# A change to a kernel

A Trainium2 kernel in raw Bass. Each change is traced through the code before it is run; then its result is given, and at the end why.

## The inputs

From the reference program:

~~~python
kernel_name = 'mk_audio_tower_d1_tok_audfeat768_r4_ad7947'
~~~

The reference program's inputs, by name, type and shape:

~~~text
x: float32 [32, 375, 192]
L0_tok_gamma: float32 [192]
L0_tok_beta: float32 [192]
L0_tok_w: float32 [192]
L0_tok_b: float32 [1]
L0_attn_w_qkv: float32 [192, 576]
L0_attn_b_qkv: float32 [576]
L0_attn_w_l: float32 [12, 12]
L0_attn_b_l: float32 [12]
L0_attn_w_w: float32 [12, 12]
L0_attn_b_w: float32 [12]
L0_attn_w_proj: float32 [192, 192]
L0_attn_b_proj: float32 [192]
L0_ffn_router_w: float32 [8, 192]
L0_ffn_Wg: float32 [8, 768, 192]
L0_ffn_Wu: float32 [8, 768, 192]
L0_ffn_Wd: float32 [8, 192, 768]
~~~

## The kernel

This version passes the check below. Parts that the changes do not touch are left out, as marked.

~~~python
import concourse.bass as bass
from concourse import mybir
from contextlib import ExitStack
F32 = mybir.dt.float32
F32R = mybir.dt.float32r
U32 = mybir.dt.uint32
I32 = mybir.dt.int32
ALU = mybir.AluOpType
ACT = mybir.ActivationFunctionType
AX = mybir.AxisListType
B, N, C = 32, 375, 192
KEEP = int(N * 0.7)
H, D = 12, 16
E, F = 8, 768
EPS = 1e-5
SCALE = D ** -0.5
TPP = 3
NP = N // TPP
XW = C + 2
GROUPS = 8
BG = B // GROUPS
STAT = BG * TPP
X_RING = 4
TILE = 88
SIZES = [TILE, TILE, KEEP - 2 * TILE]
CH = C // 2
ROWS = H * KEEP
RT = -(-ROWS // 128)
P_RING = 5
CA = 128
CB = C - CA
DUP = CA + 2 * CB
LAG_T, LAG_LO, LAG_AV, LAG_ACC = 3, 3, 4, 5
def rows_of(r):
    return min(128, ROWS - 128 * r)
def last_tile(h):
    return (KEEP * (h + 1) - 1) // 128
def last_head(r):
    return (128 * r + rows_of(r) - 1) // KEEP
# ... lines 40 to 43 left out
HEAD_PARTS = [(h, 0, h * D) for h in range(CA // D)] + \
    [(h, 1, h * D - CA + twice) for h in range(CA // D, H) for twice in (0, CB)]
W_LOADS = 9 + 8 + 3 * len(HEAD_PARTS) + 2
GH = 3
NG = H // GH
GW = GH * KEEP
BL_ROWS = (CB, CB + 32)
T = B * KEEP
REGION = -(-T // 128) * 128
TILES = (2 * T + E * 127) // 128
TILES += TILES % 2
SLOTS = -(-(E * REGION + (TILES + 2) * 128) // 128 ** 2) * 128 ** 2
HF = F // 2
BLANKS = SLOTS // 128 ** 2
def build(nc, x, gamma, beta, tok_w, tok_b, w_qkv, b_qkv, w_l, b_l, w_w, b_w, w_proj, b_proj,
          router_wT, WgT, WuT, WdT, out, xs, who, n_rows):
    outer = ExitStack()
    with outer:
        outer.enter_context(nc.allow_non_contiguous_dma(reason="biases and slot numbers"))
        def sem(name):
            return outer.enter_context(nc.semaphore(name))
        def alloc(ctx, name, shape, dt=F32):
            return ctx.enter_context(nc.sbuf_tensor(name, shape, dt))
        def sb(name, shape, dt=F32):
            return alloc(outer, name, shape, dt)
        bank = [outer.enter_context(nc.psum_tensor(f"bank{i}", [128, 512], F32)) for i in range(8)]
        ident = sb("ident", [128, 128])
        ones = sb("ones", [128, 128])
        upper = sb("upper", [TILE, TILE])
        iota8 = sb("iota8", [TILE, 3, E])
        valid = sb("valid", [TILE, 3, E])
        run = sb("run", [TILE, E])
        pair_e = sb("pair_e", [1, TILES // 2 + 1], I32)
        tile_at = sb("tile_at", [1, TILES + 2], I32)
        att = ExitStack()
        w_raw = alloc(att, "w_raw", [128, 2, 3 * C])
        wq = alloc(att, "wq", [128, 4, 2 * DUP + C], F32R)
        bqk = alloc(att, "bqk", [128, 4])
        bv = alloc(att, "bv", [TILE, C])
        wl = alloc(att, "wl", [128, 2, H])
        blr = alloc(att, "blr", [128, H])
        ww = alloc(att, "ww", [128, 2, H])
        bw = alloc(att, "bw", [128, 2])
        wp = alloc(att, "wp", [128, 2, C])
        bp = alloc(att, "bp", [TILE, C])
        rw = alloc(att, "rw", [CH, 2, E])
        half = alloc(att, "half", [TILE, 3])
        nobody = alloc(att, "nobody", [128, 128, 2], U32)
        blank = alloc(att, "blank", [128, DUP])
        idc = alloc(att, "idc", [TILE, 3])
        sel = ExitStack()
        xe = alloc(sel, "xe", [NP, B * TPP * XW])
        xe4 = xe[:].rearrange("p (b t w) -> p b t w", b=B, t=TPP)
        gw = alloc(sel, "gw", [NP, C])
        gtmp = alloc(sel, "gtmp", [NP, 2, C])
        c0 = alloc(sel, "c0", [NP, 1])
# ... lines 100 to 111 left out
        sc_wide = alloc(sel, "sc_wide", [NP, 2, TPP, NP])
        x_out = alloc(sel, "x_out", [NP, X_RING, TPP, XW])
        above = alloc(sel, "above", [NP, X_RING, TPP])
        equal = alloc(sel, "equal", [NP, X_RING, TPP])
        place = alloc(sel, "place", [NP, X_RING, TPP], U32)
        sel.close()
        x_in = alloc(att, "x_in", [TILE, 3, XW])
        hn = alloc(att, "hn", [TILE, 3, DUP])
        hnT = alloc(att, "hnT", [128, 3, KEEP], F32R)
        qs = alloc(att, "qs", [128, 2, KEEP])
        kT = alloc(att, "kT", [128, 2 * 4 * KEEP], F32R)
        v = alloc(att, "v", [TILE, 3, C])
        vb = alloc(att, "vb", [128, 2])
        qh = alloc(att, "qh", [128, 4, ROWS], F32R)
        vs = alloc(att, "vs", [TILE, 3, 2 * CA + 4 * CB], F32R)
        q_full = alloc(att, "q_full", [128, 2, 2, GW])
        nmax = alloc(att, "nmax", [128, RT])
        zsum = alloc(att, "zsum", [128, RT])
        rz = alloc(att, "rz", [128, RT])
        prob = alloc(att, "prob", [128, P_RING, 3 * TILE])
        p_hi = alloc(att, "p_hi", [TILE, 3, ROWS], F32R)
        p_lo = alloc(att, "p_lo", [TILE, 3, ROWS], F32R)
        oT = alloc(att, "oT", [128, 2, KEEP])
        x_res = alloc(att, "x_res", [TILE, 3, C])
        hres = alloc(att, "hres", [TILE, 3, C])
        n2 = alloc(att, "n2", [TILE, 3, C])
        n2T = alloc(att, "n2T", [CH, 2, KEEP])
        st2 = alloc(att, "st2", [TILE, 3, 6])
        mv2 = alloc(att, "mv2", [TILE, 3, 2])
        ve = alloc(att, "ve", [TILE, 3])
        ra = alloc(att, "ra", [TILE, 3])
        rb = alloc(att, "rb", [TILE, 3])
        lg = alloc(att, "lg", [TILE, 3, E])
        mx = alloc(att, "mx", [TILE, 3, 8])
        ix = alloc(att, "ix", [TILE, 3, 8], U32)
        ixf = alloc(att, "ixf", [TILE, 3, 2])
        oh = alloc(att, "oh", [TILE, 2, 3, E])
        ohs = alloc(att, "ohs", [TILE, 3, E])
        dl = alloc(att, "dl", [TILE, 3])
        ed = alloc(att, "ed", [TILE, 3])
        ed1 = alloc(att, "ed1", [TILE, 3])
        pos = alloc(att, "pos", [TILE, 3, E])
        posm = alloc(att, "posm", [TILE, 2, 3, E])
        slots = alloc(att, "slots", [TILE, 3, 2])
        slot_u = alloc(att, "slot_u", [TILE, 2, 3], U32)
        who_out = alloc(att, "who_out", [TILE, 2, 3, 2], U32)
        att.close()
        ffn = ExitStack()
        wg = alloc(ffn, "wg", [128, 3 * E * F], F32R)
        wu = alloc(ffn, "wu", [128, 3 * E * F], F32R)
        wd = alloc(ffn, "wd", [128, E * (F // 128) * C])
        who_all = alloc(ffn, "who_all", [128, TILES * 2], U32)
        from_row = alloc(ffn, "from_row", [128, 2], U32)
        to_row = alloc(ffn, "to_row", [128, 2], U32)
        xg = alloc(ffn, "xg", [128, 2, DUP])
        x_hi = alloc(ffn, "x_hi", [128, 2, 2, 128], F32R)
        x_lo = alloc(ffn, "x_lo", [128, 2, 2, 128], F32R)
        stage = alloc(ffn, "stage", [128, 2, 2, F])
        sg = stage[:, 0, 0, :]
        hh = stage[:, 1]
        hT = stage[:, 0, 1, :].rearrange("p (a q) -> p a q", q=128)
        yo = alloc(ffn, "yo", [128, 2, C])
        cnt = alloc(ffn, "cnt", [TILE, E])
        cnti = alloc(ffn, "cnti", [TILE, E], I32)
        cntf = alloc(ffn, "cntf", [TILE, E])
        jump = alloc(ffn, "jump", [TILE, E])
        upto = alloc(ffn, "upto", [TILE, E])
        tix = alloc(ffn, "tix", [1, TILES + 2])
        ge = alloc(ffn, "ge", [1, TILES + 2])
        te = alloc(ffn, "te", [1, TILES + 2])
        ta = alloc(ffn, "ta", [1, TILES + 2])
        trio = alloc(ffn, "trio", [1, TILES // 2 + 1])
        base8 = alloc(ffn, "base8", [TILE, E])
        ffn.close()
        dve_passed, pool_passed = sem("dve_passed"), sem("pool_passed")
        pool_c = sem("pool_c")
        consts_ready = sem("consts_ready")
        x_loaded = [sem(f"x_loaded{g}") for g in range(GROUPS)]
        tokp_loaded = sem("tokp_loaded")
        dve_prep = sem("dve_prep")
# ... lines 192 to 211 left out
        u_psum, acc_done = sem("u_psum"), sem("acc_done")
# ... lines 213 to 218 left out
        blank_ready = sem("blank_ready")
        ids_zeroed, ids_free = sem("ids_zeroed"), sem("ids_free")
        dve_post, dve_route, dve_slot = sem("dve_post"), sem("dve_route"), sem("dve_slot")
        h_stored, n_stored = sem("h_stored"), sem("n_stored")
        att_over = sem("att_over")
        wd_loaded = sem("wd_loaded")
        stage_loaded = [sem("gate_loaded"), sem("up_loaded")]
        stage_hi, split_done = sem("stage_hi"), [sem("gate_split"), sem("up_split")]
        x_hi_ready = sem("x_hi_ready")
        tab_ready = sem("tab_ready")
        dve_tab = sem("dve_tab")
        who_loaded = [sem(f"who_loaded{i}") for i in range(2)]
        index_ready = sem("index_ready")
        added = sem("added")
# ... lines 233 to 237 left out
        class Chain:
            def __init__(self, eng, signal, per):
                self.eng, self.sem, self.per, self.n, self.base = eng, signal, per, 0, 0
            def start(self, n):
                self.base, self.n = n * self.per, 0
            def mark(self, ins):
                self.n += 1
                ins.then_inc(self.sem, 1)
            def sync(self, apart=None):
                if apart is not None:
                    wait_apart(self.eng, self.sem, self.base + self.n, apart)
                else:
                    self.eng.wait_ge(self.sem, self.base + self.n)
            def link(self, ins):
                self.mark(ins)
                self.sync()
            def end(self):
                assert self.n == self.per, (self.n, self.per)
        def wait_apart(eng, signal, value, passed):
            eng.wait_ge(signal, value)
            eng.sem_inc(passed, 1)
        def wait(eng, signal, value):
            if not isinstance(value, int) or value > 0:
                eng.wait_ge(signal, value)
        def batches(eng, body):
            body(0, False, True, True)
            with eng.Fori(1, B - 1) as b:
                body(b, True, True, True)
            body(B - 1, True, True, False)
            body(B, True, False, False)
        def batches_ahead(eng, body):
            body(0, False, True, True, True)
            with eng.Fori(1, B - 2) as b:
                body(b, True, True, True, True)
            body(B - 2, True, True, True, False)
            body(B - 1, True, True, False, False)
            body(B, True, False, False, False)
# ... lines 275 to 282 left out
        def tok_rows(b, t):
            return bass.ds(b * KEEP + TILE * t, SIZES[t])
        PROJ, N2T, ROUTE, POS = 7, 14, 16, 21
        HN, HNT, QQ, KK, VV, VB = 0, 1, 3, 5, 9, 12
        def lagging(b, r, lag, prev, this):
            if r >= lag:
                return [(b, r - lag)] if this else []
            return [(b - 1, r - lag + RT)] if prev else []
        def group_slot(g):
            return (max(last_tile(GH * g + GH - 1) + 1, QQ + 6) + 1) % RT
        def lagging_heads(b, r, lag, prev, this):
            return [(bb, h, j) for j in range(2) for bb, q in lagging(b, r, lag + j, prev, this)
                    for h in range(H) if last_tile(h) == q]
        @block.sync
        def _(sp):
# ... lines 298 to 326 left out
            def load_x(b):
                sp.dma_start(x_in[:, 0:2, :], xs[bass.ds(b * N, 2 * TILE), :].rearrange("(t p) w -> p t w", p=TILE)).then_inc(x_in_loaded, 16)
                sp.dma_start(x_in[0:SIZES[2], 2, :], xs[bass.ds(b * N + 2 * TILE, SIZES[2]), :]).then_inc(x_in_loaded, 16)
            def load_res(b):
                sp.dma_start(x_res[:, 0:2, :], xs[bass.ds(b * N, 2 * TILE), 0:C].rearrange("(t p) w -> p t w", p=TILE)).then_inc(x_res_loaded, 16)
                sp.dma_start(x_res[0:SIZES[2], 2, :], xs[bass.ds(b * N + 2 * TILE, SIZES[2]), 0:C]).then_inc(x_res_loaded, 16)
            def store(b):
# ... lines 334 to 337 left out
                for c, src in ((slice(0, C), slice(0, C)), (slice(C, DUP), slice(CA, C))):
                    sp.dma_start(n_rows[bass.ds(b * KEEP, 2 * TILE), c].rearrange("(t p) w -> p t w", p=TILE), n2[:, 0:2, src]).then_inc(n_stored, 16)
                    sp.dma_start(n_rows[tok_rows(b, 2), c], n2[0:SIZES[2], 2, src]).then_inc(n_stored, 16)
            for s in range(X_RING):
                sp.wait_ge(scattered[s], 16 * TPP * (B // X_RING))
            load_x(0)
            sp.wait_ge(hn_ready, 1)
            load_x(1)
            def body(b, prev, this, nxt, nxt2):
                if nxt2:
                    sp.wait_ge(hn_ready, b + 2)
                    load_x(b + 2)
                if prev:
                    store(b - 1)
                if this:
                    load_res(b)
            batches_ahead(sp, body)
            sp.wait_ge(att_over, 4)
            sp.wait_ge(n_stored, 64 * B + 64)
            sp.wait_ge(h_stored, 32 * B + 32)
            def load_expert(e, k):
                for dst, c, rows in ((stage[:, k, 0, :], 0, CA), (stage[0:CB, k, 1, :], CA, CB), (stage[CB:CA, k, 1, :], CA, CB)):
                    sp.dma_start(dst, (WgT, WuT)[k][c:c + rows, bass.ds(e * F, F)]).then_inc(stage_loaded[k], 16)
            for k in range(2):
                load_expert(0, k)
            sp.dma_start(wd[:], WdT).then_inc(wd_loaded, 16)
            with sp.Fori(1, E) as e:
                for k in range(2):
                    sp.wait_ge(split_done[k], e)
                    load_expert(e, k)
            sp.wait_ge(tab_ready, 1)
            sp.wait_ge(ids_sent, 16 * 6 * B)
            def load_who(i, s, n):
                at = sp.value_load(tile_at[0:1, bass.ds(i, 1)], min_val=0, max_val=SLOTS - 128)
                if not isinstance(n, int):
                    sp.wait_ge(who_loaded[s], 16 * n)
                sp.dma_start(who_all[:, bass.ds(2 * i, 2)], who[bass.ds(at, 128), :]).then_inc(who_loaded[s], 16)
# ... lines 375 to 381 left out
        def _(pool):
            for dst, src in ((gtmp[:, 0], gamma), (gtmp[:, 1], beta), (gw[:], tok_w), (tb[:], tok_b)):
                pool.dma_start(dst, src.partition_broadcast(NP)).then_inc(tokp_loaded, 16)
            ch = Chain(pool, pool_c, 0)
            ch.link(pool.memset(ident[:], 0.0))
# ... lines 387 to 497 left out
            def body(b, prev, this, nxt, nxt2):
                if this:
                    v_lo(b)
                if nxt:
                    pool.wait_ge(qs_ready, b + 2)
                    q_scaled(b + 1, 0)
                    q_scaled(b + 1, 1)
                if prev:
                    normalize(b - 1)
                if nxt:
                    q_scaled(b + 1, 2)
                if this:
                    residual(b)
                if nxt:
                    q_scaled(b + 1, 3)
                if nxt2:
                    hn_make(b + 2)
                if prev:
                    send_ids(b - 1)
                    pool.wait_ge(ids_sent, 16 * 6 * b)
                    pool.sem_inc(ids_free, 1)
            hn_make(0)
            hn_make(1)
            pool.wait_ge(ids_zeroed, 16 * (BLANKS + 2))
            pool.sem_inc(ids_free, 1)
            pool.wait_ge(w_loaded, 16 * W_LOADS)
# ... lines 524 to 529 left out
            pool.wait_ge(att_over, 4)
            ch.link(pool.iota(tix[:], pattern=[[1, TILES + 2]], base=0, channel_multiplier=0,
                              allow_small_or_imprecise_dtypes=True))
            ch.link(pool.iota(base8[:], pattern=[[REGION, E]], base=0, channel_multiplier=0,
                              allow_small_or_imprecise_dtypes=True))
            pool.sem_inc(prep_ready, 1)
            def gather(i, s, n):
                pool.wait_ge(who_loaded[s], 16 * n + 16)
                wait(pool, xgT_psum, i - 1)
                pool.tensor_copy(from_row[:, s:s + 1], who_all[:, bass.ds(2 * i, 1)]).then_inc(index_ready, 1)
            def gather_go(i, s, n):
                pool.indirect_dma_start(out=xg[:, s, :], out_offset=None, in_=n_rows,
                                        in_offset=bass.IndirectOffsetOnAxis(ap=from_row[:, s:s + 1], axis=0)).then_inc(xg_loaded[s], 16)
            def add(i, s):
                wait(pool, added, 16 * i)
                pool.tensor_copy(to_row[:, s:s + 1], who_all[:, bass.ds(2 * i, 1)]).then_inc(index_ready, 1)
            def add_go(i, s):
                pool.indirect_dma_start(out=out, out_offset=bass.IndirectOffsetOnAxis(ap=to_row[:, s:s + 1], axis=0),
                                        in_=yo[:, s, :], in_offset=None, compute_op=ALU.add).then_inc(added, 16)
            def step(i, s, n):
                gather(i, s, n)
# ... lines 551 to 570 left out
        def _(act):
# ... lines 572 to 588 left out
            def hnT_out(b):
                act.wait_ge(hnT_psum, b + 1)
                for j in range(2):
                    ins = nc.scalar.activation(hnT[:, 2 * j, :], bank[6 + j][:, 0:KEEP], ACT.Copy)
                ins.then_inc(hnT_hi, 1)
# ... lines 594 to 617 left out
            def q_hi(b, g):
                k = b * NG + g
                for j in range(2):
                    act.wait_ge(q_full_ready, 2 * k + j + 1)
                    nc.scalar.activation(qh[:, 2 * j, g * GW:(g + 1) * GW], q_full[:, g % 2, j, :], ACT.Copy).then_inc(qh_hi, 1)
            def exp_out(b, r):
# ... lines 624 to 626 left out
                nc.scalar.activation(prob[0:n, r % P_RING, 0:KEEP], bank[r % 2][0:n, 0:KEEP], ACT.Exp,
                                     bias=nmax[0:n, r:r + 1], accum_out=zsum[0:n, r:r + 1]).then_inc(exp_done, 1)
            def p_hi_out(b, r):
                n = rows_of(r)
                act.wait_ge(t_psum, b * RT + r + 1)
                nc.scalar.activation(p_hi[:, :, 128 * r:128 * r + n],
                                     bank[2 + r % 2][0:TILE, 0:384].rearrange("p (t q) -> p t q", t=3)[:, :, 0:n],
                                     ACT.Copy).then_inc(p_hi_ready, 1)
            def v_hi_a(b):
                act.wait_ge(v_ready, b + 1)
                wait(act, u_psum, b * 2 * H - 1)
                nc.scalar.activation(vs[:, :, 0:CA], v[:, :, 0:CA], ACT.Copy).then_inc(vhi_ready, 1)
            def v_hi_b(b):
                wait(act, u_psum, b * 2 * H)
                nc.scalar.activation(vs[:, :, 2 * CA:2 * CA + CB], v[:, :, CA:C], ACT.Copy)
                nc.scalar.activation(vs[:, :, 2 * CA + 2 * CB:2 * CA + 3 * CB], v[:, :, CA:C], ACT.Copy).then_inc(vhi_ready, 1)
            def soft2(b):
                act.wait_ge(dl_ready, b + 1)
                nc.scalar.activation(ed[:], dl[:], ACT.Exp).then_inc(ed_ready, 1)
            def body(b, prev, this, nxt):
                for r in range(RT):
                    if nxt and r == HNT + 1:
                        hnT_out(b + 1)
                    if nxt and r == QQ + 1:
                        q_out(b + 1)
                    if nxt and r == KK + 1:
                        k_out(b + 1)
                    if prev and r == N2T + 1:
                        n2T_out(b - 1)
                    if prev and r == ROUTE + 4:
                        soft2(b - 1)
                    for bb, q in lagging(b, r, LAG_T, prev, this):
                        p_hi_out(bb, q)
                    if this:
                        exp_out(b, r)
                    for bb, q in lagging(b, r, 1, prev, this):
                        row_scale(bb, q)
                    if this and r == LAG_AV:
                        v_hi_a(b)
                    if this and r == LAG_AV + 1:
                        v_hi_b(b)
                    for g in range(NG):
                        if group_slot(g) == r and g < NG - 1 and nxt:
                            act.wait_ge(s_psum, b * RT + last_tile(GH * g + GH - 1) + 1)
                            q_hi(b + 1, g)
                        if group_slot(g) == r and g == NG - 1 and this and prev:
                            act.wait_ge(s_psum, b * RT)
                            q_hi(b, g)
            act.wait_ge(w_loaded, 16 * W_LOADS)
# ... lines 676 to 683 left out
            for row in BL_ROWS:
                ins = nc.scalar.activation(qh[row:row + 1, 3, :].rearrange("p (h n) -> p h n", h=H),
                                           blr[row:row + 1, :].unsqueeze(2).to_broadcast([1, H, KEEP]), ACT.Copy)
            ins.then_inc(bl_hi, 1)
            for g in range(NG):
                q_hi(0, g)
            batches(act, body)
            act.wait_ge(n2T_ready, B)
            act.sem_inc(att_over, 1)
            act.wait_ge(att_over, 4)
            with act.Fori(0, E) as e:
                for k, w in enumerate((wg, wu)):
                    act.wait_ge(stage_loaded[k], 48 * e + 48)
                    for j in range(2):
                        ins = nc.scalar.activation(w[:, bass.ds(e * F + 2 * j * E * F, F)], stage[:, k, j, :], ACT.Copy)
                    ins.then_inc(stage_hi, 1)
            def x_hi_out(i, s):
                act.wait_ge(xgT_psum, i + 1)
                wait(act, gu_psum, 2 * i - 2)
                nc.scalar.activation(x_hi[:, s], bank[6][:, 0:256].rearrange("p (j q) -> p j q", j=2), ACT.Copy).then_inc(x_hi_ready, 1)
            def gate(i, k):
                act.wait_ge(gu_psum, 2 * i + k + 1)
                wait(act, hh_ready, 2 * i + k - 1)
                nc.scalar.activation(sg[:, k * HF:(k + 1) * HF], bank[2 * k][:, 0:HF], ACT.Silu).then_inc(silu_done, 1)
            def hT_out(i):
                act.wait_ge(hT_psum, i + 1)
                wait(act, y_psum, i)
                for k in range(2):
                    ins = nc.scalar.activation(hT[:, 3 * k:3 * k + 3, :], bank[4 + k][:, 0:384].rearrange("p (a q) -> p a q", a=3),
                                               ACT.Copy)
                ins.then_inc(hT_ready, 1)
            def pair(n, first, last):
                for s in range(2):
                    i = 2 * n + s
# ... lines 718 to 730 left out
        def _(pe):
# ... lines 732 to 749 left out
            HN_PRODUCTS = ((0, 0), (0, 1), (1, 0), (2, 2), (3, 2))
# ... lines 751 to 771 left out
            def scores(b, r):
                n = rows_of(r)
                if r == 0:
                    pe.wait_ge(kT_ready, b + 1)
                pe.wait_ge(qh_lo, 2 * (b * NG + last_head(r) // GH + 1))
                wait(pe, exp_done, b * RT + before(r, 2))
                products = ((0, 0), (1, 0), (0, 1), (2, 2), (3, 3))
                for i, (q, k) in enumerate(products):
                    ins = pe.matmul(bank[r % 2][0:n, 0:KEEP], qh[:, q, 128 * r:128 * r + n],
                                    kT[:, bass.ds((b & 1) * 4 * KEEP + k * KEEP, KEEP)], start=(i == 0), stop=(i == len(products) - 1))
                ins.then_inc(s_psum, 1)
# ... lines 783 to 822 left out
                        ins = pe.matmul(bank[6][0:n, E * t:E * t + E], n2T[:, k, TILE * t:TILE * t + n], rw[:, k, :], start=(k == 0), stop=(k == 1))
                ins.then_inc(router_psum, 1)
            def pos_in(b):
                pe.wait_ge(oh_ready, b + 1)
                pe.matmul(bank[7][0:TILE, 0:3 * E], upper[:], ohs[:].rearrange("p t e -> p (t e)"), start=True, stop=True)
                pe.matmul(bank[7][0:TILE, 3 * E:6 * E], ones[0:TILE, 0:TILE], ohs[:].rearrange("p t e -> p (t e)"), start=True, stop=True).then_inc(pos_psum, 1)
            def body(b, prev, this, nxt):
                for r in range(RT):
                    if this:
                        scores(b, r)
                    for bb, q in lagging(b, r, LAG_T, prev, this):
                        turn(bb, q)
                    for bb, h, j in lagging_heads(b, r, LAG_AV, prev, this):
                        av(bb, h, j)
                    if nxt and r == HNT:
                        hnT_in(b + 1)
                    if nxt and r == QQ:
                        pe.wait_ge(hnT_ready, b + 2)
                        qk_in(b + 1, 0, q_psum)
                    if nxt and r == KK:
                        pe.wait_ge(qs_ready, b + 2)
                        qk_in(b + 1, 1, k_psum)
                    if prev and r == PROJ:
                        if nxt:
                            pe.wait_ge(kT_ready, b + 2)
                        proj(b - 1)
                    if nxt and r == VV:
                        if prev:
                            pe.wait_ge(hres_ready, b)
                        else:
                            pe.wait_ge(kT_ready, b + 2)
                        v_in(b + 1)
                    if nxt and r == VB:
                        vb_in(b + 1)
                    if prev and r == N2T:
                        if nxt:
                            pe.wait_ge(vb_ready, b + 2)
                        n2T_in(b - 1)
                    if prev and r == ROUTE:
                        route_in(b - 1)
                    if prev and r == POS:
                        pos_in(b - 1)
# ... lines 865 to 876 left out
            pe.wait_ge(bl_ready, 1)
            batches(pe, body)
            pe.wait_ge(pos_psum, B)
            pe.sem_inc(att_over, 1)
            pe.wait_ge(att_over, 4)
            pe.wait_ge(tab_ready, 1)
            for k in range(2):
                pe.wait_ge(split_done[k], E)
            pe.wait_ge(wd_loaded, 16)
            def x_turn(i, s, n):
                pe.wait_ge(xg_loaded[s], 16 * n + 16)
                wait(pe, x_lo_ready, i)
                for j in range(2):
                    ins = pe.transpose(bank[6][:, 128 * j:128 * j + 128], xg[:, s, j * CA:(j + 1) * CA], ident[:])
                ins.then_inc(xgT_psum, 1)
            def gate_up(i, s, k, at):
                pe.wait_ge(x_lo_ready, i + 1)
                wait(pe, hh_ready, 2 * i + k - 1)
                products = ((x_hi[:, s, 0], 0), (x_lo[:, s, 0], 0), (x_hi[:, s, 0], 1), (x_hi[:, s, 1], 2), (x_lo[:, s, 1], 2))
                for c, w in enumerate((wg, wu)):
# ... lines 897 to 900 left out
            def h_turn(i, s):
                pe.wait_ge(hh_ready, 2 * i + 2)
                wait(pe, hT_ready, i)
                for c in range(F // 128):
                    ins = pe.transpose(bank[4 + c // 3][:, 128 * (c % 3):128 * (c % 3) + 128], hh[:, s, 128 * c:128 * c + 128], ident[:])
                ins.then_inc(hT_psum, 1)
# ... lines 907 to 936 left out
        def _(dve):
# ... lines 938 to 1010 left out
            def q_lo(b, g):
                k = b * NG + g
                at = slice(g * GW, (g + 1) * GW)
                dve.wait_ge(qh_hi, 2 * k + 1)
                dve.tensor_tensor(qh[:, 1, at], q_full[:, g % 2, 0, :], qh[:, 0, at].bitcast(F32), ALU.subtract).then_inc(qh_lo, 1)
                dve.wait_ge(qh_hi, 2 * k + 2)
                dve.tensor_tensor(qh[0:CB, 3, at], q_full[0:CB, g % 2, 1, :], qh[0:CB, 2, at].bitcast(F32), ALU.subtract).then_inc(qh_lo, 1)
# ... lines 1018 to 1038 left out
            def row_max(b, r):
                n = rows_of(r)
                dve.wait_ge(s_psum, b * RT + r + 1)
                dve.tensor_reduce(nmax[0:n, r:r + 1], bank[r % 2][0:n, 0:KEEP], AX.X, ALU.max, negate=True).then_inc(max_done, 1)
# ... lines 1043 to 1132 left out
            def slot_pick(b):
                c = slot_c
                c.link(dve.tensor_tensor(posm[:], oh[:], pos[:].unsqueeze(1).to_broadcast([TILE, 2, 3, E]), ALU.mult))
                c.link(dve.tensor_reduce(slots[:].rearrange("p t k -> p k t"), posm[:], AX.X, ALU.add))
                dve.tensor_copy(slot_u[:], slots[:].rearrange("p t k -> p k t"))
                c.link(dve.tensor_copy(who_out[:, :, :, 0], idc[:].unsqueeze(1).to_broadcast([TILE, 2, 3])))
                dve.tensor_scalar(idc[:], idc[:], float(KEEP), None, ALU.add).then_inc(slots_ready, 1)
                c.end()
            def body(b, prev, this, nxt):
                for r in range(RT):
                    if this:
                        row_max(b, r)
                    for bb, q in lagging(b, r, 1, prev, this):
                        row_recip(bb, q)
                    for bb, q in lagging(b, r, LAG_LO, prev, this):
                        p_lo_out(bb, q)
                    for bb, h, j in lagging_heads(b, r, LAG_ACC, prev, this):
                        accumulate(bb, h, j)
                    if nxt and r == HNT + 1:
                        hnT_lo(b + 1)
                    if nxt and r == KK + 1:
                        k_lo(b + 1)
                    for g in range(NG):
                        if group_slot(g) + 1 == r and g < NG - 1 and nxt:
                            q_lo(b + 1, g)
                        if group_slot(g) + 1 == r and g == NG - 1 and this and prev:
                            q_lo(b, g)
                    if prev and r == PROJ + 1:
                        hres_out(b - 1)
                    if prev and r == PROJ + 2:
                        norm_out(b - 1)
                    if nxt and r == VV + 1:
                        v_out(b + 1)
                    if nxt and r == VB + 1:
                        vb_out(b + 1)
                    if prev and r == ROUTE + 1:
                        route_out(b - 1)
                    if prev and r == ROUTE + 2:
                        route_rank(b - 1)
                    if prev and r == ROUTE + 4:
                        route_hot(b - 1)
                    if prev and r == ROUTE + 5:
                        route_weights(b - 1)
                    if prev and r == POS + 1:
                        slot_out(b - 1)
                    if prev and r == POS + 2:
                        slot_pick(b - 1)
            dve.tensor_scalar(bqk[:, 0:2], bqk[:, 0:2], SCALE, None, ALU.mult).then_inc(bq_ready, 1)
            dve.wait_ge(w_hi_ready, 1)
            for j in range(2):
# ... lines 1183 to 1190 left out
            low = BL_ROWS[1]
            dve.tensor_tensor(qh[low:low + 1, 3, :].rearrange("p (h n) -> p h n", h=H),
                              blr[low:low + 1, :].unsqueeze(2).to_broadcast([1, H, KEEP]),
                              qh[low:low + 1, 3, :].bitcast(F32).rearrange("p (h n) -> p h n", h=H), ALU.subtract).then_inc(bl_ready, 1)
            for g in range(NG):
                q_lo(0, g)
            batches(dve, body)
            dve.wait_ge(slots_ready, B)
            dve.sem_inc(att_over, 1)
            dve.wait_ge(att_over, 4)
            dve.wait_ge(prep_ready, 2)
            tb_c = Chain(dve, dve_tab, 0)
            L = tb_c.link
            L(dve.tensor_tensor(cnt[:], run[:], base8[:], ALU.subtract))
            L(dve.tensor_scalar(cnti[:], cnt[:], 127.0, None, ALU.add))
            L(dve.tensor_scalar(cnti[:], cnti[:], 7, None, ALU.logical_shift_right))
# ... lines 1207 to 1219 left out
            L(dve.tensor_scalar(ta[:], tix[:], 128.0, None, ALU.mult))
            for e in range(E):
                L(dve.tensor_scalar(ge[:], tix[:], upto[0:1, e:e + 1], None, ALU.is_ge))
                L(dve.scalar_tensor_tensor(out=ta[:], in0=ge[:], scalar=jump[0:1, e:e + 1], in1=ta[:], op0=ALU.mult, op1=ALU.add))
            L(dve.tensor_copy(tile_at[:], ta[:]))
            dve.sem_inc(tab_ready, 1)
            with dve.Fori(0, E) as e:
                for k, w in enumerate((wg, wu)):
                    dve.wait_ge(stage_hi, 2 * e + k + 1)
                    dve.tensor_tensor(w[:, bass.ds(e * F + E * F, F)], stage[:, k, 0, :], w[:, bass.ds(e * F, F)].bitcast(F32), ALU.subtract)
                    last = w[CB:CA, bass.ds(e * F + 2 * E * F, F)]
                    dve.tensor_tensor(last, stage[CB:CA, k, 1, :], last.bitcast(F32), ALU.subtract).then_inc(split_done[k], 1)
            def x_lo_out(i, s):
                dve.wait_ge(x_hi_ready, i + 1)
                dve.tensor_tensor(x_lo[:, s], bank[6][:, 0:256].rearrange("p (j q) -> p j q", j=2), x_hi[:, s].bitcast(F32),
                                  ALU.subtract).then_inc(x_lo_ready, 1)
            def mult(i, s, k):
                dve.wait_ge(silu_done, 2 * i + k + 1)
                wait(dve, hT_psum, i - 1)
                dve.tensor_tensor(hh[:, s, k * HF:(k + 1) * HF], sg[:, k * HF:(k + 1) * HF], bank[2 * k + 1][:, 0:HF], ALU.mult).then_inc(hh_ready, 1)
            def y_out(i, s, n):
                dve.wait_ge(y_psum, i + 1)
                dve.wait_ge(who_loaded[s], 16 * n + 16)
                wait(dve, added, 16 * i - 16)
                dve.tensor_scalar(yo[:, s, :], bank[7][:, 0:C], who_all[:, bass.ds(2 * i + 1, 1)].bitcast(F32), None, ALU.mult).then_inc(y_ready, 1)
            def pair(n, first, last):
                for s in range(2):
                    i = 2 * n + s
# ... lines 1248 to 1260 left out
def kernel(x, L0_tok_gamma, L0_tok_beta, L0_tok_w, L0_tok_b, L0_attn_w_qkv, L0_attn_b_qkv, L0_attn_w_l,
           L0_attn_b_l, L0_attn_w_w, L0_attn_b_w, L0_attn_w_proj, L0_attn_b_proj, L0_ffn_router_w,
           L0_ffn_Wg, L0_ffn_Wu, L0_ffn_Wd):
    import numpy as np
    import concourse.bacc as bacc
    from concourse.bass_utils import run_bass_kernel_spmd
    def up(w):
        return np.ascontiguousarray(np.asarray(w).reshape(E * F, C).T)
    down = np.ascontiguousarray(np.transpose(np.asarray(L0_ffn_Wd).reshape(E, C, F // 128, 128), (3, 0, 2, 1))).reshape(128, -1)
    arrays = {
        "x": x, "gamma": L0_tok_gamma, "beta": L0_tok_beta, "tok_w": L0_tok_w, "tok_b": L0_tok_b,
        "w_qkv": L0_attn_w_qkv, "b_qkv": L0_attn_b_qkv, "w_l": L0_attn_w_l, "b_l": L0_attn_b_l,
        "w_w": L0_attn_w_w, "b_w": L0_attn_b_w, "w_proj": L0_attn_w_proj, "b_proj": L0_attn_b_proj,
        "router_wT": np.ascontiguousarray(np.asarray(L0_ffn_router_w).T),
# ... lines 1275 to 1278 left out
    ins = [nc.dram_tensor(name, a.shape, mybir.dt.from_np(a.dtype), kind="ExternalInput").ap() for name, a in arrays.items()]
    out = nc.dram_tensor("out", (T + 128, C), F32, kind="ExternalOutput").ap()
    xs = nc.dram_tensor("xs", (B * N, XW), F32, kind="Internal").ap()
    who = nc.dram_tensor("who", (SLOTS, 2), U32, kind="Internal").ap()
    n_rows = nc.dram_tensor("n_rows", (T + 128, DUP), F32, kind="Internal").ap()
# ... lines 1284 to 1287 left out
~~~

## The check

Each version is built for the chip and then run in the instruction-level simulator with its race detector on. The run must end, and the outputs must be finite and agree with the reference within bounds. A version can fail by a data race, a semaphore race, a deadlock, NaN or inf, wrong values, a read of memory that it has not written, or a refusal by the build. The simulator fills memory that was never written with NaN and refuses most reads of bytes that still belong to an earlier tile.

## Change 1, to the kernel above

~~~diff
--- before.py
+++ after.py
@@ -54,6 +54,7 @@
 TILES += TILES % 2
 SLOTS = -(-(E * REGION + (TILES + 2) * 128) // 128 ** 2) * 128 ** 2
 HF = F // 2
+EARLY = 2
 BLANKS = SLOTS // 128 ** 2
 def build(nc, x, gamma, beta, tok_w, tok_b, w_qkv, b_qkv, w_l, b_l, w_w, b_w, w_proj, b_proj,
           router_wT, WgT, WuT, WdT, out, xs, who, n_rows):
@@ -75,22 +76,6 @@
         run = sb("run", [TILE, E])
         pair_e = sb("pair_e", [1, TILES // 2 + 1], I32)
         tile_at = sb("tile_at", [1, TILES + 2], I32)
-        att = ExitStack()
-        w_raw = alloc(att, "w_raw", [128, 2, 3 * C])
-        wq = alloc(att, "wq", [128, 4, 2 * DUP + C], F32R)
-        bqk = alloc(att, "bqk", [128, 4])
-        bv = alloc(att, "bv", [TILE, C])
-        wl = alloc(att, "wl", [128, 2, H])
-        blr = alloc(att, "blr", [128, H])
-        ww = alloc(att, "ww", [128, 2, H])
-        bw = alloc(att, "bw", [128, 2])
-        wp = alloc(att, "wp", [128, 2, C])
-        bp = alloc(att, "bp", [TILE, C])
-        rw = alloc(att, "rw", [CH, 2, E])
-        half = alloc(att, "half", [TILE, 3])
-        nobody = alloc(att, "nobody", [128, 128, 2], U32)
-        blank = alloc(att, "blank", [128, DUP])
-        idc = alloc(att, "idc", [TILE, 3])
         sel = ExitStack()
         xe = alloc(sel, "xe", [NP, B * TPP * XW])
         xe4 = xe[:].rearrange("p (b t w) -> p b t w", b=B, t=TPP)
@@ -115,22 +100,38 @@
         equal = alloc(sel, "equal", [NP, X_RING, TPP])
         place = alloc(sel, "place", [NP, X_RING, TPP], U32)
         sel.close()
+        att = ExitStack()
+        p_hi = alloc(att, "p_hi", [TILE, 3, ROWS], F32R)
+        p_lo = alloc(att, "p_lo", [TILE, 3, ROWS], F32R)
+        qh = alloc(att, "qh", [128, 4, ROWS], F32R)
+        kT = alloc(att, "kT", [128, 2 * 4 * KEEP], F32R)
+        q_full = alloc(att, "q_full", [128, 2, 2, GW])
+        w_raw = alloc(att, "w_raw", [128, 2, 3 * C])
+        wq = alloc(att, "wq", [128, 4, 2 * DUP + C], F32R)
+        vs = alloc(att, "vs", [TILE, 3, 2 * CA + 4 * CB], F32R)
+        prob = alloc(att, "prob", [128, P_RING, 3 * TILE])
+        hnT = alloc(att, "hnT", [128, 3, KEEP], F32R)
+        hn = alloc(att, "hn", [TILE, 3, DUP])
         x_in = alloc(att, "x_in", [TILE, 3, XW])
-        hn = alloc(att, "hn", [TILE, 3, DUP])
-        hnT = alloc(att, "hnT", [128, 3, KEEP], F32R)
+        v = alloc(att, "v", [TILE, 3, C])
         qs = alloc(att, "qs", [128, 2, KEEP])
-        kT = alloc(att, "kT", [128, 2 * 4 * KEEP], F32R)
-        v = alloc(att, "v", [TILE, 3, C])
+        nobody = alloc(att, "nobody", [128, 128, 2], U32)
+        blank = alloc(att, "blank", [128, DUP])
+        bv = alloc(att, "bv", [TILE, C])
+        bqk = alloc(att, "bqk", [128, 4])
+        wl = alloc(att, "wl", [128, 2, H])
+        blr = alloc(att, "blr", [128, H])
+        ww = alloc(att, "ww", [128, 2, H])
+        bw = alloc(att, "bw", [128, 2])
+        wp = alloc(att, "wp", [128, 2, C])
+        bp = alloc(att, "bp", [TILE, C])
+        rw = alloc(att, "rw", [CH, 2, E])
+        half = alloc(att, "half", [TILE, 3])
+        idc = alloc(att, "idc", [TILE, 3])
         vb = alloc(att, "vb", [128, 2])
-        qh = alloc(att, "qh", [128, 4, ROWS], F32R)
-        vs = alloc(att, "vs", [TILE, 3, 2 * CA + 4 * CB], F32R)
-        q_full = alloc(att, "q_full", [128, 2, 2, GW])
         nmax = alloc(att, "nmax", [128, RT])
         zsum = alloc(att, "zsum", [128, RT])
         rz = alloc(att, "rz", [128, RT])
-        prob = alloc(att, "prob", [128, P_RING, 3 * TILE])
-        p_hi = alloc(att, "p_hi", [TILE, 3, ROWS], F32R)
-        p_lo = alloc(att, "p_lo", [TILE, 3, ROWS], F32R)
         oT = alloc(att, "oT", [128, 2, KEEP])
         x_res = alloc(att, "x_res", [TILE, 3, C])
         hres = alloc(att, "hres", [TILE, 3, C])
@@ -166,10 +167,8 @@
         xg = alloc(ffn, "xg", [128, 2, DUP])
         x_hi = alloc(ffn, "x_hi", [128, 2, 2, 128], F32R)
         x_lo = alloc(ffn, "x_lo", [128, 2, 2, 128], F32R)
-        stage = alloc(ffn, "stage", [128, 2, 2, F])
-        sg = stage[:, 0, 0, :]
-        hh = stage[:, 1]
-        hT = stage[:, 0, 1, :].rearrange("p (a q) -> p a q", q=128)
+        sg = alloc(ffn, "sg", [128, F])
+        hT = alloc(ffn, "hT", [128, F // 128, 128])
         yo = alloc(ffn, "yo", [128, 2, C])
         cnt = alloc(ffn, "cnt", [TILE, E])
         cnti = alloc(ffn, "cnti", [TILE, E], I32)
@@ -182,6 +181,9 @@
         ta = alloc(ffn, "ta", [1, TILES + 2])
         trio = alloc(ffn, "trio", [1, TILES // 2 + 1])
         base8 = alloc(ffn, "base8", [TILE, E])
+        hh = alloc(ffn, "hh", [128, 2, F])
+        w3 = [w[:].rearrange("p (j e f) -> p j e f", j=3, e=E) for w in (wg, wu)]
+        raw3 = [w.bitcast(F32) for w in w3]
         ffn.close()
         dve_passed, pool_passed = sem("dve_passed"), sem("pool_passed")
         pool_c = sem("pool_c")
@@ -222,8 +224,9 @@
         h_stored, n_stored = sem("h_stored"), sem("n_stored")
         att_over = sem("att_over")
         wd_loaded = sem("wd_loaded")
-        stage_loaded = [sem("gate_loaded"), sem("up_loaded")]
-        stage_hi, split_done = sem("stage_hi"), [sem("gate_split"), sem("up_split")]
+        raw_loaded = [[sem(f"{name}_loaded{e}") for e in range(E)] for name in ("gate", "up")]
+        first_hi, rest_hi, both_hi = sem("first_hi"), [sem("gate_rest_hi"), sem("up_rest_hi")], sem("both_hi")
+        first_split, rest_split = sem("first_split"), [sem("gate_rest_split"), sem("up_rest_split")]
         x_hi_ready = sem("x_hi_ready")
         tab_ready = sem("tab_ready")
         dve_tab = sem("dve_tab")
@@ -259,12 +262,12 @@
         def wait(eng, signal, value):
             if not isinstance(value, int) or value > 0:
                 eng.wait_ge(signal, value)
-        def batches(eng, body):
+        def batches(eng, body, between=None):
             body(0, False, True, True)
             with eng.Fori(1, B - 1) as b:
                 body(b, True, True, True)
             body(B - 1, True, True, False)
-            body(B, True, False, False)
+            body(B, True, False, False, between)
         def batches_ahead(eng, body):
             body(0, False, True, True, True)
             with eng.Fori(1, B - 2) as b:
@@ -355,16 +358,6 @@
             sp.wait_ge(att_over, 4)
             sp.wait_ge(n_stored, 64 * B + 64)
             sp.wait_ge(h_stored, 32 * B + 32)
-            def load_expert(e, k):
-                for dst, c, rows in ((stage[:, k, 0, :], 0, CA), (stage[0:CB, k, 1, :], CA, CB), (stage[CB:CA, k, 1, :], CA, CB)):
-                    sp.dma_start(dst, (WgT, WuT)[k][c:c + rows, bass.ds(e * F, F)]).then_inc(stage_loaded[k], 16)
-            for k in range(2):
-                load_expert(0, k)
-            sp.dma_start(wd[:], WdT).then_inc(wd_loaded, 16)
-            with sp.Fori(1, E) as e:
-                for k in range(2):
-                    sp.wait_ge(split_done[k], e)
-                    load_expert(e, k)
             sp.wait_ge(tab_ready, 1)
             sp.wait_ge(ids_sent, 16 * 6 * B)
             def load_who(i, s, n):
@@ -533,6 +526,12 @@
             ch.link(pool.iota(base8[:], pattern=[[REGION, E]], base=0, channel_multiplier=0,
                               allow_small_or_imprecise_dtypes=True))
             pool.sem_inc(prep_ready, 1)
+            for e in range(E):
+                for k in range(2):
+                    pool.wait_ge(raw_loaded[k][e], 16)
+                    pool.tensor_copy(w3[k][0:CB, 2, e, :], raw3[k][0:CB, 2, e, :]).then_inc(both_hi, 1)
+                pool.wait_ge(rest_hi[1], e + 1)
+                pool.tensor_tensor(w3[1][CB:CA, 2, e, :], raw3[1][CB:CA, 2, e, :], hh[CB:CA, 1, :], ALU.subtract).then_inc(rest_split[1], 1)
             def gather(i, s, n):
                 pool.wait_ge(who_loaded[s], 16 * n + 16)
                 wait(pool, xgT_psum, i - 1)
@@ -643,8 +642,10 @@
             def soft2(b):
                 act.wait_ge(dl_ready, b + 1)
                 nc.scalar.activation(ed[:], dl[:], ACT.Exp).then_inc(ed_ready, 1)
-            def body(b, prev, this, nxt):
+            def body(b, prev, this, nxt, heads_over=None):
                 for r in range(RT):
+                    if heads_over is not None and r == LAG_AV + 1:
+                        heads_over()
                     if nxt and r == HNT + 1:
                         hnT_out(b + 1)
                     if nxt and r == QQ + 1:
@@ -687,16 +688,26 @@
             ins.then_inc(bl_hi, 1)
             for g in range(NG):
                 q_hi(0, g)
-            batches(act, body)
+            def load_weights():
+                act.wait_ge(u_psum, 2 * H * B)
+                act.wait_ge(ids_zeroed, 16 * (BLANKS + 2))
+                for e in range(E):
+                    for k in range(2):
+                        src = (WgT, WuT)[k][:, e * 2 * F:(e + 1) * 2 * F].rearrange("p (j f) -> p j f", j=2)
+                        nc.scalar.dma_start(raw3[k][:, 1:3, e, :], src).then_inc(raw_loaded[k][e], 16)
+                nc.scalar.dma_start(wd[:], WdT).then_inc(wd_loaded, 16)
+            batches(act, body, load_weights)
             act.wait_ge(n2T_ready, B)
             act.sem_inc(att_over, 1)
+            for e in range(E):
+                for k in range(2):
+                    act.wait_ge(raw_loaded[k][e], 16)
+                    nc.scalar.activation(w3[k][:, 0, e, :], raw3[k][:, 1, e, :], ACT.Copy).then_inc(first_hi, 1)
+                    wait(act, rest_split[k], e)
+                    nc.scalar.activation(hh[CB:CA, k, :].bitcast(F32R), raw3[k][CB:CA, 2, e, :], ACT.Copy).then_inc(rest_hi[k], 1)
             act.wait_ge(att_over, 4)
-            with act.Fori(0, E) as e:
-                for k, w in enumerate((wg, wu)):
-                    act.wait_ge(stage_loaded[k], 48 * e + 48)
-                    for j in range(2):
-                        ins = nc.scalar.activation(w[:, bass.ds(e * F + 2 * j * E * F, F)], stage[:, k, j, :], ACT.Copy)
-                    ins.then_inc(stage_hi, 1)
+            for k in range(2):
+                act.wait_ge(rest_split[k], E)
             def x_hi_out(i, s):
                 act.wait_ge(xgT_psum, i + 1)
                 wait(act, gu_psum, 2 * i - 2)
@@ -826,7 +837,7 @@
                 pe.wait_ge(oh_ready, b + 1)
                 pe.matmul(bank[7][0:TILE, 0:3 * E], upper[:], ohs[:].rearrange("p t e -> p (t e)"), start=True, stop=True)
                 pe.matmul(bank[7][0:TILE, 3 * E:6 * E], ones[0:TILE, 0:TILE], ohs[:].rearrange("p t e -> p (t e)"), start=True, stop=True).then_inc(pos_psum, 1)
-            def body(b, prev, this, nxt):
+            def body(b, prev, this, nxt, heads_over=None):
                 for r in range(RT):
                     if this:
                         scores(b, r)
@@ -880,8 +891,10 @@
             pe.sem_inc(att_over, 1)
             pe.wait_ge(att_over, 4)
             pe.wait_ge(tab_ready, 1)
+            pe.wait_ge(first_split, 2 * E)
+            pe.wait_ge(both_hi, 2 * E)
             for k in range(2):
-                pe.wait_ge(split_done[k], E)
+                pe.wait_ge(rest_split[k], E)
             pe.wait_ge(wd_loaded, 16)
             def x_turn(i, s, n):
                 pe.wait_ge(xg_loaded[s], 16 * n + 16)
@@ -1138,7 +1151,7 @@
                 c.link(dve.tensor_copy(who_out[:, :, :, 0], idc[:].unsqueeze(1).to_broadcast([TILE, 2, 3])))
                 dve.tensor_scalar(idc[:], idc[:], float(KEEP), None, ALU.add).then_inc(slots_ready, 1)
                 c.end()
-            def body(b, prev, this, nxt):
+            def body(b, prev, this, nxt, heads_over=None):
                 for r in range(RT):
                     if this:
                         row_max(b, r)
@@ -1194,9 +1207,17 @@
                               qh[low:low + 1, 3, :].bitcast(F32).rearrange("p (h n) -> p h n", h=H), ALU.subtract).then_inc(bl_ready, 1)
             for g in range(NG):
                 q_lo(0, g)
+            def split(e):
+                for k in range(2):
+                    dve.wait_ge(first_hi, 2 * e + k + 1)
+                    dve.tensor_tensor(w3[k][:, 1, e, :], raw3[k][:, 1, e, :], raw3[k][:, 0, e, :], ALU.subtract).then_inc(first_split, 1)
+                dve.wait_ge(rest_hi[0], e + 1)
+                dve.tensor_tensor(w3[0][CB:CA, 2, e, :], raw3[0][CB:CA, 2, e, :], hh[CB:CA, 0, :], ALU.subtract).then_inc(rest_split[0], 1)
             batches(dve, body)
             dve.wait_ge(slots_ready, B)
             dve.sem_inc(att_over, 1)
+            for e in range(EARLY):
+                split(e)
             dve.wait_ge(att_over, 4)
             dve.wait_ge(prep_ready, 2)
             tb_c = Chain(dve, dve_tab, 0)
@@ -1223,12 +1244,8 @@
                 L(dve.scalar_tensor_tensor(out=ta[:], in0=ge[:], scalar=jump[0:1, e:e + 1], in1=ta[:], op0=ALU.mult, op1=ALU.add))
             L(dve.tensor_copy(tile_at[:], ta[:]))
             dve.sem_inc(tab_ready, 1)
-            with dve.Fori(0, E) as e:
-                for k, w in enumerate((wg, wu)):
-                    dve.wait_ge(stage_hi, 2 * e + k + 1)
-                    dve.tensor_tensor(w[:, bass.ds(e * F + E * F, F)], stage[:, k, 0, :], w[:, bass.ds(e * F, F)].bitcast(F32), ALU.subtract)
-                    last = w[CB:CA, bass.ds(e * F + 2 * E * F, F)]
-                    dve.tensor_tensor(last, stage[CB:CA, k, 1, :], last.bitcast(F32), ALU.subtract).then_inc(split_done[k], 1)
+            for e in range(EARLY, E):
+                split(e)
             def x_lo_out(i, s):
                 dve.wait_ge(x_hi_ready, i + 1)
                 dve.tensor_tensor(x_lo[:, s], bank[6][:, 0:256].rearrange("p (j q) -> p j q", j=2), x_hi[:, s].bitcast(F32),
@@ -1265,7 +1282,9 @@
     import concourse.bacc as bacc
     from concourse.bass_utils import run_bass_kernel_spmd
     def up(w):
-        return np.ascontiguousarray(np.asarray(w).reshape(E * F, C).T)
+        rows = np.asarray(w).reshape(E, F, C).transpose(2, 0, 1)
+        last = rows[CA:C]
+        return np.stack([rows[0:CA], np.concatenate([last, last])], axis=2).reshape(128, -1)
     down = np.ascontiguousarray(np.transpose(np.asarray(L0_ffn_Wd).reshape(E, C, F // 128, 128), (3, 0, 2, 1))).reshape(128, -1)
     arrays = {
         "x": x, "gamma": L0_tok_gamma, "beta": L0_tok_beta, "tok_w": L0_tok_w, "tok_b": L0_tok_b,
~~~

### Trace

1. The hunks, in order:
- `EARLY = 2` is added.
- The small `att` buffers leave their place below `sel`. `att` now opens after `sel.close()`, with `p_hi, p_lo, qh, kT, q_full` first.
- `stage` becomes `sg` and `hT`, with `hh` allocated last. `w3`/`raw3` are views of `wg`/`wu`.
- Semaphores `stage_*` and `split_done` become `raw_loaded[k][e]`, `first_hi`, `rest_hi`, `both_hi`, `first_split` and `rest_split`.
- `batches` gains `between`, and the act, pe and dve bodies gain `heads_over`.
- SP loses `load_expert` and the `wd` load.
- Pool gains rounding copies and the up-half subtraction.
- ACT issues the weight loads inside the tail body, then converts before its own `att_over` wait.
- PE waits on the new counts.
- DVE gains `split(e)`, two calls of it before `att_over`.
- The host `up` now yields `[128, E*2*F]`.

2. Constants: KEEP = 262, ROWS = 3144, GW = 786, RT = 25, DUP = 256, T = 8384. TILES = 17784 // 128 = 138, already even. Outer buffers: 512+512+352+96+96+32+280+560 = 2440 B per partition.

3. Does the space still fit? Relative to the end of the outer buffers, `ffn` has `wg` 0..73728, `wu` ..147456, `wd` ..184320, `who_all` ..185424, the row indices ..185440, `xg` ..187488, `x_hi` ..189536, `x_lo` ..191584, `sg` ..194656, `hT` ..197728, `yo` ..199264. Five 32 B tables reach 199424, four 560 B rows 201664, `trio` 201944, `base8` 201976, `hh` 208120. With 2440 that is 210560 B, against about 208 KiB usable in the Trainium skill's SBUF page. The removed `stage` was 12288 B and its replacements are 3072+3072+6144 = 12288 B, so the total is unchanged.

4. The `att` map: `p_hi` 0..37728, `p_lo` ..75456, `qh` ..125760, `kT` ..134144, `q_full` ..146720, `w_raw` ..151328, `wq` ..162592, `vs` ..168736, `prob` ..174016, `hnT` ..177160, `hn` ..180232, `x_in` ..182560, `v` ..184864, `qs` ..186960, `nobody` and `blank` ..189008, the biases and `wp`, `bp` ..192344, then `rw, half, idc, vb` ..192440, the statistics ..192740, `oT` ..194836, `x_res` ..197140, `hres` ..199444, `n2` ..201748, `n2T` ..203844. `st2`..`rb` end at 203976, `lg, mx, ix, ixf` at 204288, `oh` 204480, `ohs` 204576, `dl` 204588, `ed` 204600, `ed1` 204612, `pos` 204708, `posm` 204900, `slots` and `slot_u` 204948, `who_out` 204996.

5. Do early weights touch live `sel` data? `w_raw` starts at 146720, while the printed `sel` buffers begin with `xe` of 74496 B and add `sc_wide` 3000 and `x_out` 9312. Lines 100 to 111 are left out, so the end of `sel` cannot be formed. The `qh` bias-row writes follow lines 676 to 683, also left out. No finding rests here.

6. Do the early DMAs overwrite live attention data? They fill `raw3[k][:,1:3]`: gate 24576..73728, up 98304..147456, and `wd` 147456..184320. These cover `p_hi`, `p_lo`, `qh`, `kT`, `q_full`, `w_raw` through `x_in`, and part of `v`. `act.wait_ge(u_psum, 2 * H * B)` asks for 24*32 = 768 increments, the last heads' products. Those consume the probabilities and `vs`; the `scores` matmuls, which read the queries and keys, come earlier on PE, and `v` fed `vs` earlier. The late `proj` weights lie at 190040 and above. For the printed accesses the count closes this.

7. Are the layouts consistent? `up` stacks two `[128,E,F]` arrays on axis 2, giving `[128,E,2,F]`. The slice `e*2F:(e+1)*2F` is split as `(j f)`, matching destination `[:,1:3,e,:]`. Plane 0 becomes hi, plane 1 raw minus hi, and plane 2 holds rounded rows 0..63 and the residue in rows 64..127, the old arrangement. `up` duplicates `last`, supplying rows 64..127. Pool touches SBUF only, and `CB:CA` starts at partition 64 for both inputs.

8. Can the new waits cycle? ACT adds 1 to `att_over`, then at e=1 waits `rest_split[1] >= 1`, given by Pool after `att_over` reaches 4. Pool needs `rest_hi[1] >= 1`, given at e=0. DVE's `split(0)` and `split(1)` need `first_hi` 2 and 4 and `rest_hi[0]` 1 and 2. DVE increments `att_over` before `split(0)`, so the four arrivals do not depend on it. At e=2 ACT needs `rest_split[0] >= 2`, available from the early calls. `split(2)` comes after the table and needs `prep_ready`, which Pool signals before its loop. At e=7 both counts reach 8. No cycle, and each `raw_loaded` has one DMA, so 16 means landed.

9. What does ACT write before `att_over` is 4? First `w3[k][:,0,e,:]`: gate 0..24576 is in `p_hi`, up 73728..98304 is in `p_lo`/`qh`, finished by step 6. Then `hh[CB:CA, k, :]`: for k=0 bytes 201976..205048 on partitions 64..127, for k=1 205048..208120. By these sums, which leave out padding, the first range holds `n2T` from byte 201976 on and every routing buffer up to `who_out` at 204996, on partitions 64..87 of TILE = 88.

10. Is that routing data finished by then? For e=0, `wait(act, rest_split[k], e)` has value 0 and emits nothing. The other conditions are `raw_loaded[0][0] >= 16`, `n2T_ready >= B` and program order after the tail body. `n2T` itself is plausibly closed: `soft2(B-1)` waits `dl_ready >= B`, downstream of the router product. `ed` differs: `soft2` writes it with `ed_ready`, and its consumer is DVE's routing, which follows. ACT neither waits for that read nor for anything DVE does afterwards.

11. The printed `slot_pick(B-1)` settles it without hidden lines. In the tail body DVE runs it at r = POS+2 = 23. It reads `oh` (204288..204480) and `pos`, writes and reads `posm` and `slots`, and writes `slot_u` and `who_out[:, :, :, 0]`, all inside `hh`. PE's `pos_in(B-1)` reads `ohs` at 204480..204576 at r = 21. ACT's last printed dependency on DVE in that body is `dl_ready` at r = 20. Could `att_over` protect them? ACT increments it before the loop but waits for 4 only after it. Pool's `send_ids(B-1)` must send the ids too, and ACT has no wait for it.

12. Could alignment padding separate the ranges? `att` has more small tensors before its end than `ffn` has before `hh`, so per-tensor rounding pushes the routing buffers further in, and the 6144 B of `hh` still cover them. Partitions 64..87 are common to both.

13. Ranking: the order ACT `hh` write against DVE `slot_pick` and PE `pos_in` is missing on every schedule, although actual damage depends on timing. Counts and totals close elsewhere. The forecast is a data race reported on the early `hh` write against last-batch routing data; corrupted slot numbers would be a secondary symptom.

Verdict before the run: it fails with a data race (chance of passing: 7 in 100).

### Result

The version read memory that it had not written, or went out of bounds.

~~~text
RuntimeError: Attempt to read data for sbuf tensor ed (id: 83) accessed memory that's potentially conflicting with
  - hh (line 67, 
~~~

## Trying a fix

Steps 9 to 11 found this fault: the message's `ed`, at 204588 in step 4's map, lies inside the early-written `hh` plane 0. The message is cut after `line 67, `. The repair must give `hh` bytes whose attention data is dead before `n2T_ready >= B`.

~~~diff
--- before.py
+++ after.py
@@ -162,4 +162,5 @@
         wu = alloc(ffn, "wu", [128, 3 * E * F], F32R)
         wd = alloc(ffn, "wd", [128, E * (F // 128) * C])
+        hh = alloc(ffn, "hh", [128, 2, F])
         who_all = alloc(ffn, "who_all", [128, TILES * 2], U32)
         from_row = alloc(ffn, "from_row", [128, 2], U32)
@@ -182,5 +183,4 @@
         trio = alloc(ffn, "trio", [1, TILES // 2 + 1])
         base8 = alloc(ffn, "base8", [TILE, E])
-        hh = alloc(ffn, "hh", [128, 2, F])
         w3 = [w[:].rearrange("p (j e f) -> p j e f", j=3, e=E) for w in (wg, wu)]
         raw3 = [w.bitcast(F32) for w in w3]
~~~

`hh` now takes 184320..190464: the end of `v`, `qs`, the blanks, early biases and the start of `wp`. The last projection precedes `n2T_ready >= B`, so these are likely dead. The total is unchanged. `who_all` through `base8` move up 6144 bytes and may cover routing data, but are written after `att_over` reaches 4; the buffers over stored rows also follow SP's store waits. A hidden late reader of a small bias is the main risk. Chance of passing: 85 in 100.

The patched version failed with a data race.

~~~text
RaceCondition: Serialization hazard (Pool instruction with Q7 core 0 reading SBUF partitions 64-79 then Pool instruction with Q7 core 4 reading SBUF partitions 64-79): the earlier instruction is Pool instruction #1283 and engine Pool is only synchronized with Pool instructions through #1280 when the current instruction issues; two Q7 cores both reading, or both writing, the same 16 SBUF partitions at the same time can corrupt data and hang the Pool engine (seen on trn2 hardware). Make the Pool engine wait for the earlier instruction's completion before it issues the current one.
Earlier instruction:
I-987 :  PL TensorTensor wait:S[up_rest_hi]>=8 out=[dt.float32r@wu_set+1197312:[[18432, 64], [1, 768]]] in=[dt.float32@wu_set+1197312:[[18432, 64], [1, 768]], dt.float32@hh_set+99072:[[1536, 64], [1, 768]]] op=AluOpType.subtract  update:S[up_rest_split]++1
Current instruction:
[cut]
~~~

### A second try, on top of the first

The `ed` refusal is gone and no message names `hh` as conflicting; a second fault that it hid now shows. The earlier instruction is Pool's eighth up-half subtraction: it waits for `up_rest_hi` 8 and works on 64 partitions from `CB` = 64, so core 0 serves 64-79. The current instruction is cut. By printed order it is likely `gather(0, 0, 0)`, whose `tensor_copy` into `from_row` spans 128 partitions from 0, so core 4 reads 64-79. That copy waits for `who_loaded`, which does not follow this subtraction. Change 1 set this off by adding the Pool loop. Within it the copies stay on 0-63 and the subtractions on 64-127, so they never share partitions. Pool has to wait for `rest_split[1]` to reach `E` once, after the loop; waiting inside `gather` would repeat it.

~~~diff
--- before.py
+++ after.py
@@ -533,4 +533,5 @@
                 pool.wait_ge(rest_hi[1], e + 1)
                 pool.tensor_tensor(w3[1][CB:CA, 2, e, :], raw3[1][CB:CA, 2, e, :], hh[CB:CA, 1, :], ALU.subtract).then_inc(rest_split[1], 1)
+            pool.wait_ge(rest_split[1], E)
             def gather(i, s, n):
                 pool.wait_ge(who_loaded[s], 16 * n + 16)
~~~

Each of the `E` = 8 subtractions adds 1 to `rest_split[1]`, and nothing printed adds more, so 8 means that all have completed before any 128-partition Pool instruction issues. Their inputs come from ACT and the weight DMAs, neither of which waits for a gather, so no cycle arises. Space does not change. The remaining risk is a fault in the expert phase, whose later instructions may not have been checked yet. Chance of passing: 88 in 100.

The patched version passed the check.

The run confirms both repairs together; the patched version was not run on a chip. The patch cures both faults and keeps the early loads, conversions and DVE splits. It gives up only Pool's freedom to issue the first gather work before its last subtraction completes. That `qs`, the biases and `wp` have no later reader, and that the cut instruction is the first gather copy, rested partly on left-out lines. The `hh` move passed only together with the wait.

## Why change 1 failed

Two rules decide the case. The check text says that the simulator refuses most reads of bytes that still belong to an earlier tile. ACT's early `hh` write had no wait for the readers of the last routing data, because at e = 0 `wait(act, rest_split[k], e)` emits nothing. Formerly ACT wrote no ffn buffer before `att_over` reached 4.

The second fault is one between Pool's own cores. The Trainium skill's GPSIMD page says that consecutive Pool instructions are not a barrier between Q7 cores. In a Pool compute instruction the cores are counted from the operand's start partition, so an instruction that starts at 64 and one that starts at 0 and reaches past partition 63 put different cores on the same partitions. Before the change DVE did these subtractions, and the printed Pool lines of the expert phase had none.

A chip is at risk too: engines are ordered only by semaphores, so `ed` could hold weight values. The overlap of two cores that both read, or both write, one group of 16 partitions is a real hazard on trn2.

The trace in hindsight. Steps 9 to 11 reached the real overlap, and step 10 named `ed`. Step 13 went wrong: "The forecast is a data race reported on the early `hh` write". It assumed the race detector would speak first. The check text printed beside it says that the simulator "refuses most reads of bytes that still belong to an earlier tile". `hh` and `ed` are different tensors on shared bytes, so a read of `ed` after the `hh` write falls under that rule.

Step 9 gives the shared partitions as 64..87 for everything; `n2T` has CH = 96 partitions, so its overlap is 64..95. The byte totals of steps 2 to 4 recount correctly.

The trace missed the second fault. Step 7 noted that `CB:CA` starts at partition 64 for both inputs, and step 8 looked only for cycles. Neither asked which Q7 core serves those partitions, nor what Pool issues next. Step 13's "Counts and totals close elsewhere" passed over it.

To carry over. When a phase's first writes move ahead of the barrier that ended the previous phase, lay out both phases' bytes and check every overlapped buffer's last reader. If the two sides are differently named tensors, expect this simulator's refusal of a foreign tile's bytes as a candidate first failure, beside a race report.
